# A change to a kernel

A Trainium2 kernel in Tile for eight cores. Each change is traced through the code before it is run; then its result is given, and at the end why.

## The inputs

From the reference program:

~~~python
kernel_name = 'mk_adj_preln_d2_adj_r2_cf1188'
~~~

The reference program's inputs, by name, type and shape, before any split over the cores:

~~~text
x: bfloat16 [2048, 512]
adj: bfloat16 [2048, 2048]
L1_gnn_W: bfloat16 [8, 512, 64]
L1_gnn_a1: bfloat16 [8, 64]
L1_gnn_a2: bfloat16 [8, 64]
L1_gnn_W1: bfloat16 [256, 512]
L1_gnn_b1: bfloat16 [256]
L1_gnn_W2: bfloat16 [128, 256]
L1_gnn_b2: bfloat16 [128]
L1_gnn_W3: bfloat16 [256, 128]
L1_gnn_b3: bfloat16 [256]
L1_gnn_W4: bfloat16 [512, 256]
L1_gnn_b4: bfloat16 [512]
~~~

## The kernel

This version passes the check below.

~~~python
import contextlib
from concourse.libnrt import PhysicalAddress, get_dma_mask_from_physical, logical_to_physical_core_id
from concourse import mybir
import concourse.bass as bass
BF = mybir.dt.bfloat16
F32 = mybir.dt.float32
ALU = mybir.AluOpType
AF = mybir.ActivationFunctionType
AX = mybir.AxisListType
GROUPS = [list(range(8))]
K1 = 8
K2 = 12
P1 = 7
BIG = 1e30
LIMIT = 60.0
NWARM = 18
def input_shard_spec():
    return {}
def kernel(tc, ins, outs):
    nc = tc.nc
    V, A, P, T = nc.vector, nc.scalar, nc.gpsimd, nc.tensor
    x, adj = ins["x"], ins["adj"]
    out = outs[0]
    A.preload_act_table_set("natural_log_exp_and_others")
    def gather(dst, src, i):
        inc = cc.remote_dma_broadcast_einops(dst, src, remote_sem=cc.sems[i], repeat="R p f -> S p R f")
        cc.wait_inc(cc.sems[i], inc, acquire=[dst])
    with contextlib.ExitStack() as es:
        sb = es.enter_context(tc.sbuf_pool(name="sb", bufs=1))
        pt = es.enter_context(tc.psum_pool(name="pt", bufs=2))
        pm = es.enter_context(tc.psum_pool(name="pm", bufs=3))
        pa = es.enter_context(tc.psum_pool(name="pa", bufs=2))
        po = es.enter_context(tc.psum_pool(name="po", bufs=1))
        ident = sb.tile([128, 128], BF, name="ident")
        onesf = sb.tile([128, 128], BF, name="onesf")
        P.memset(onesf[:], 1.0)
        P.affine_select(ident[:], onesf[:], pattern=[[-1, 128]], compare_op=ALU.is_equal, fill=0.0,
                        base=0, channel_multiplier=1)
        stat = sb.tile([128, 8, 4], F32, name="stat")
        zf0 = sb.tile([128, 4096], BF, name="zf0")
        zf1 = sb.tile([128, 4096], BF, name="zf1")
        zf0c = [zf0[:, c * 2048:(c + 1) * 2048].rearrange("p (r f) -> p r f", r=8) for c in range(2)]
        dall = sb.tile([128, 8, 32], F32, name="dall")
        wst = [sb.tile([128, 8, 3, 2, 66], BF, name=f"wst{j}") for j in range(4)]
        cl = sb.tile([128, 8, 128], BF, name="cl")
        P.memset(cl[:], 0.0)
        P.memset(cl[32:33], 1.0)
        fin = [zf0[:].rearrange("p (r f) -> p r f", r=8), zf1[:].rearrange("p (r f) -> p r f", r=8)]
        cc = es.enter_context(tc.collective(replica_groups=GROUPS, sems=12,
                                            shared_outs=[stat[:], zf0[:], zf1[:], dall[:], cl[:], *(w[:] for w in wst)]))
        ET = mybir.EngineType
        es.enter_context(tc.manual_schedule(engines={ET.PE, ET.Activation, ET.DVE, ET.Pool}))
        zeros = sb.tile([128, 512], BF, name="zeros")
        V.memset(zeros[:], 0.0)
        epst = sb.tile([128, 1], F32, name="epst")
        V.memset(epst[:], 1e-5)
        rr = sb.tile([128, 8, 256], BF, name="rr")
        P.memset(rr[:], 0.0)
        P.tensor_scalar(rr[0:8], ident[0:8, 0:8].unsqueeze(2).to_broadcast([8, 8, 256]), -1.0, None, op0=ALU.mult)
        l0_cm = tc.sbuf_pool(name="l0", bufs=1)
        l0 = l0_cm.__enter__()
        row0 = nc.sync.partition_id() * 256
        arow = l0.tile([128, 2, 2048], BF, name="arow")
        acol = l0.tile([128, 16, 256], BF, name="acol")
        xo = sb.tile([128, 2, 512], BF, name="xo")
        xf = l0.tile([128, 16, 512], BF, name="xf")
        nc.sync.dma_start(out=xo[:], in_=x[bass.ds(row0, 256), :].rearrange("(t p) f -> p t f", p=128))
        for q in range(4):
            nc.sync.dma_start(out=arow[:, :, q * 512:(q + 1) * 512],
                              in_=adj[bass.ds(row0, 256), q * 512:(q + 1) * 512].rearrange("(t p) m -> p t m", p=128))
        for q in range(4):
            nc.sync.dma_start(out=acol[:, q * 4:(q + 1) * 4, :],
                              in_=adj[q * 512:(q + 1) * 512, bass.ds(row0, 256)].rearrange("(k p) n -> p k n", p=128))
        def load_x(lo, hi):
            nc.sync.dma_start(out=xf[:, lo:hi, :], in_=x[lo * 128:hi * 128, :].rearrange("(k p) f -> p k f", p=128))
        load_x(0, 4)
        load_x(4, 7)
        o1p = po.tile([128, 2, 256], F32, name="o1p", tag="o1p")
        def warm(n):
            for _ in range(n):
                T.matmul(o1p[:].rearrange("p a n -> p (a n)"), lhsT=zeros[:, 0:128], rhs=zeros[:], start=True, stop=False, skip_group_check=True)
        warm(8)
        st = sb.tile([128, 2, 6], F32, name="st")
        mv = sb.tile([128, 2, 2], F32, name="mv")
        for t in range(2):
            V.bn_stats(st[:, t, :], xo[:, t, :])
            V.bn_aggr(mv[:, t, :], st[:, t, :])
        vare = sb.tile([128, 2], F32, name="vare")
        nmean = sb.tile([128, 2], F32, name="nmean")
        V.tensor_scalar(vare[:], mv[:, :, 1], 1e-5, None, op0=ALU.add)
        sqv = sb.tile([128, 2], F32, name="sqv")
        V.tensor_scalar(nmean[:], mv[:, :, 0], -1.0, None, op0=ALU.mult)
        rsum = sb.tile([128, 2, 5], F32, name="rsum")
        V.memset(rsum[:, :, 4:5], 1.0)
        junk = l0.tile([128, 2, 512], BF, name="junk")
        at = sb.tile([128, 16, 256], BF, name="at")
        sp = l0.tile([128, 16, 256], BF, name="sp")
        rs = sb.tile([128, 2], F32, name="rs")
        tps = []
        degp = pm.tile([128, 2], F32, name="degp", tag="mm")
        T.matmul(degp[:], lhsT=zeros[:, 0:128], rhs=zeros[:, 0:2], start=True, stop=False, skip_group_check=True)
        def sum_cols(q):
            for k in range(q * 4, q * 4 + 4):
                for t in range(2):
                    T.matmul(degp[:, t:t + 1], lhsT=acol[:, k, t * 128:(t + 1) * 128], rhs=onesf[:, 0:1], start=False,
                             stop=k == 15, skip_group_check=True)
        def sum_rows(q):
            A.activation(junk[:, 0, :], arow[:, 0, q * 512:(q + 1) * 512], AF.Copy, scale=0.5, accum_out=rsum[:, 0, q:q + 1])
            V.tensor_scalar(junk[:, 1, :], arow[:, 1, q * 512:(q + 1) * 512], 0.5, 0.0, op0=ALU.mult, op1=ALU.add,
                            accum_out=rsum[:, 1, q:q + 1])
        def turn(q):
            tps.append(pt.tile([128, 4, 256], BF, name="tp", tag="tp"))
            for kk in range(4):
                for t in range(2):
                    k = q * 4 + kk
                    T.transpose(tps[q][:, kk, t * 128:(t + 1) * 128], arow[:, t, k * 128:(k + 1) * 128], ident[:])
        def keep(eng, q):
            (eng.copy if eng is A else eng.tensor_copy)(at[:, q * 4:(q + 1) * 4, :], tps[q][:])
        def add_s(q):
            V.tensor_tensor(sp[:, q * 4:(q + 1) * 4, :], at[:, q * 4:(q + 1) * 4, :], acol[:, q * 4:(q + 1) * 4, :], op=ALU.add)
        sum_rows(0)
        turn(0)
        keep(A, 0)
        sum_rows(1)
        turn(1)
        keep(V, 1)
        sum_rows(2)
        sum_rows(3)
        turn(2)
        sum_cols(0)
        sum_cols(1)
        turn(3)
        sum_cols(2)
        sum_cols(3)
        keep(A, 2)
        V.tensor_reduce(rs[:], rsum[:], axis=AX.X, op=ALU.add)
        A.activation(sqv[:], vare[:], AF.Ln)
        A.activation(sqv[:], sqv[:], AF.Exp, scale=0.5)
        keep(V, 3)
        add_s(0)
        warm(NWARM)
        deg = sb.tile([128, 2], F32, name="deg")
        qq_ = sb.tile([128, 2], F32, name="qq_")
        pay = sb.tile([128, 2, 2], F32, name="pay")
        dinv = sb.tile([128, 2], F32, name="dinv")
        dhal = sb.tile([128, 2], F32, name="dhal")
        V.scalar_tensor_tensor(deg[:], degp[:], 0.5, rs[:], op0=ALU.mult, op1=ALU.add)
        V.scalar_tensor_tensor(qq_[:], deg[:], 1e-30, vare[:], op0=ALU.max, op1=ALU.mult)
        add_s(1)
        A.activation(qq_[:], qq_[:], AF.Ln)
        A.activation(qq_[:], qq_[:], AF.Exp, scale=-0.5)
        V.scalar_tensor_tensor(pay[:, :, 0], deg[:], 0.0, qq_[:], op0=ALU.is_gt, op1=ALU.mult)
        V.tensor_mul(pay[:, :, 1], nmean[:], pay[:, :, 0])
        gather(stat[:], pay[:].rearrange("p t c -> p (t c)"), 0)
        for k in (7, 10, 13):
            V.tensor_copy(xf[:, k, 0:1], pay[:, 0, 0:1])
        add_s(2)
        load_x(7, 10)
        load_x(10, 13)
        load_x(13, 16)
        wsb = sb.tile([128, 4, 8, 64], BF, name="wsb")
        ab = sb.tile([128, 2, 512], BF, name="ab")
        w1 = sb.tile([128, 2, 512], BF, name="w1")
        w2 = sb.tile([128, 256], BF, name="w2")
        w3 = sb.tile([128, 2, 128], BF, name="w3")
        w4 = sb.tile([128, 4, 256], BF, name="w4")
        bb = sb.tile([128, 8], BF, name="bb")
        b4 = sb.tile([128, 512], BF, name="b4")
        for tl in (wsb[:, 0, 0, 0:1], wsb[:, 1, 0, 0:1], wsb[:, 2, 0, 0:1], wsb[:, 3, 0, 0:1], ab[:, 0, 0:1], ab[:, 1, 0:1],
                   w2[:, 0:1], w3[:, 0, 0:1]):
            P.tensor_copy(tl, pay[:, 0, 0:1])
        for kt in range(4):
            nc.sync.dma_start(out=wsb[:, kt], in_=ins["L1_gnn_W"][:, kt * 128:(kt + 1) * 128, :].rearrange("h p d -> p h d"))
        nc.sync.dma_start(out=ab[:, 0, :], in_=ins["L1_gnn_a1"][:, :].flatten().partition_broadcast(128))
        nc.sync.dma_start(out=ab[:, 1, :], in_=ins["L1_gnn_a2"][:, :].flatten().partition_broadcast(128))
        nc.sync.dma_start(out=w2[:], in_=ins["L1_gnn_W2"][:, :])
        nc.sync.dma_start(out=w3[:], in_=ins["L1_gnn_W3"][:, :].rearrange("(t p) f -> p t f", p=128))
        g = l0.tile([128, 16, 512], BF, name="g")
        for k in range(16):
            sc, bi = stat[:, k // 2, (k % 2) * 2:(k % 2) * 2 + 1], stat[:, k // 2, (k % 2) * 2 + 1:(k % 2) * 2 + 2]
            if k in (1, 3, 6, 8, 10, 12, 14):
                A.activation(g[:, k, :], xf[:, k, :], AF.Relu, bias=bi, scale=sc)
                continue
            eng = P if k == 15 else V
            eng.tensor_scalar(g[:, k, :], xf[:, k, :], sc, bi, op0=ALU.mult, op1=ALU.add)
            if k in (0, 2, 15):
                eng.tensor_scalar(g[:, k, :], g[:, k, :], 0.0, None, op0=ALU.max)
            elif k in (5, 9, 13):
                two = g[:, 4:6, :] if k == 5 else g[:, k - 2:k + 1:2, :]
                V.tensor_scalar(two, two, 0.0, None, op0=ALU.max)
            if k == 2:
                add_s(3)
        go = l0.tile([128, 2, 512], BF, name="go")
        V.tensor_mul(dinv[:], sqv[:], pay[:, :, 0])
        V.tensor_scalar(dhal[:], dinv[:], 0.5, None, op0=ALU.mult)
        for t in range(2):
            V.tensor_scalar(go[:, t, :], xo[:, t, :], pay[:, t, 0:1], pay[:, t, 1:2], op0=ALU.mult, op1=ALU.add)
            V.tensor_scalar(go[:, t, :], go[:, t, :], 0.0, dinv[:, t:t + 1], op0=ALU.max, op1=ALU.mult)
        wa = sb.tile([128, 4, 2, 8], BF, name="wa")
        wt = l0.tile([128, 4, 2, 8, 64], BF, name="wt")
        waf = sb.tile([128, 4, 2, 8], F32, name="waf")
        wrep = sb.tile([128, 4, 8, 128], BF, name="wrep")
        def mul_wa(eng, i, c):
            eng.tensor_tensor(wt[:, c, i], wsb[:, c], ab[:, i, :].rearrange("p (h d) -> p h d", h=8), op=ALU.mult)
        def sum_wa(i, c):
            V.tensor_reduce(waf[:, c, i, :], wt[:, c, i], axis=AX.X, op=ALU.add)
        mask = sb.tile([128, 16, 256], BF, name="mask")
        mbias = sb.tile([128, 16 - K2, 256], BF, name="mbias")
        atg = at[:].rearrange("p (r t) n -> p t r n", t=2)
        V.tensor_scalar(mask[:].rearrange("p (t r) n -> p t r n", t=2), atg, 0.0, None, op0=ALU.is_gt)
        V.tensor_scalar(mbias[:], atg[:, 1, K2 - 8:8], 0.0, -BIG, op0=ALU.is_le, op1=ALU.mult)
        zo = [l0.tile([128, 512], BF, name=f"zo{t}") for t in range(2)]
        zps = [pm.tile([128, 512], F32, name="zp", tag="mm") for t in range(2)]
        for t, k in [(t, k) for k in range(8) for t in range(2)] + [(t, k) for t in range(2) for k in range(8, 16)]:
            T.matmul(zps[t][:], lhsT=sp[:, k, t * 128:(t + 1) * 128], rhs=g[:, k, :], start=k == 0, stop=k == 15)
        for t in range(2):
            V.scalar_tensor_tensor(zo[t][:], zps[t][:], dhal[:, t:t + 1], go[:, t, :], op0=ALU.mult, op1=ALU.add)
            if t == 0:
                for c in range(2):
                    gather(zf0c[c], zo[0][:, c * 256:c * 256 + 256], 1 if c == 0 else 10)
            else:
                gather(fin[1], zo[1][:], 2)
                for tl in (w1[:, 0, 0:1], w4[:, 0, 0:1], bb[:, 0:1], bb[:, 2:3], bb[:, 3:4], b4[:, 0:1]):
                    P.tensor_copy(tl, zo[1][:, 0:1])
                nc.sync.dma_start(out=w1[:], in_=ins["L1_gnn_W1"][:, :].rearrange("(t p) f -> p t f", p=128))
                nc.sync.dma_start(out=b4[:], in_=ins["L1_gnn_b4"][:].partition_broadcast(128))
                nc.sync.dma_start(out=w4[:], in_=ins["L1_gnn_W4"][:, :].rearrange("(t p) f -> p t f", p=128))
                nc.sync.dma_start(out=bb[:, 0:2], in_=ins["L1_gnn_b1"][:].rearrange("(t p) -> p t", p=128))
                nc.sync.dma_start(out=bb[:, 2:3], in_=ins["L1_gnn_b2"][:].rearrange("(t p) -> p t", p=128))
                nc.sync.dma_start(out=bb[:, 3:5], in_=ins["L1_gnn_b3"][:].rearrange("(t p) -> p t", p=128))
            for c in (2 * t, 2 * t + 1):
                mul_wa(V, 0, c)
                sum_wa(0, c)
                if t == 0:
                    mul_wa(P, 1, c)
        V.tensor_copy(wa[:, :, 0], waf[:, :, 0])
        P.tensor_copy(wrep[:], wa[:, :, 0, :].unsqueeze(3).to_broadcast([128, 4, 8, 128]))
        for c in range(4):
            if c >= 2:
                mul_wa(V, 1, c)
            sum_wa(1, c)
        V.tensor_copy(wa[:, :, 1], waf[:, :, 1])
        bf32 = sb.tile([128, 5], F32, name="bf32")
        w1t = sb.tile([128, 4, 256], BF, name="w1t")
        w2t = sb.tile([128, 2, 128], BF, name="w2t")
        w3t = sb.tile([128, 256], BF, name="w3t")
        w4t = sb.tile([128, 2, 512], BF, name="w4t")
        tp = pt.tile([128, 4, 128], BF, name="tp2", tag="tp")
        for c in range(2):
            T.transpose(tp[:, c, :], w2[:, c * 128:(c + 1) * 128], ident[:])
            T.transpose(tp[:, 2 + c, :], w3[:, c, :], ident[:])
        A.copy(w2t[:], tp[:, 0:2, :])
        A.copy(w3t[:], tp[:, 2:4, :].rearrange("p a b -> p (a b)"))
        st2 = sb.tile([128, 2, 6], F32, name="st2")
        mv2 = sb.tile([128, 2, 2], F32, name="mv2")
        rs2 = sb.tile([128, 2], F32, name="rs2")
        nb2 = sb.tile([128, 2], F32, name="nb2")
        h2 = sb.tile([128, 2, 512], BF, name="h2")
        h2t = sb.tile([128, 4, 256], BF, name="h2t")
        yps = [pm.tile([128, 512], F32, name="yp", tag="mm") for t in range(2)]
        for t in range(2):
            T.matmul(yps[t][:], lhsT=ident[:], rhs=xo[:, t, :], start=True, stop=False, skip_group_check=True)
        for c in range(2):
            for t in range(2):
                for r in range(8):
                    T.matmul(yps[t][:, c * 256:c * 256 + 256], lhsT=at[:, r * 2, t * 128:(t + 1) * 128], rhs=zf0c[c][:, r, :],
                             start=False, stop=False, skip_group_check=True)
        for t in range(2):
            for r in range(8):
                T.matmul(yps[t][:], lhsT=at[:, r * 2 + 1, t * 128:(t + 1) * 128], rhs=fin[1][:, r, :],
                         start=False, stop=r == 7, skip_group_check=True)
        l0_cm.__exit__(None, None, None)
        at_cm = tc.sbuf_pool(name="att", bufs=1)
        ap_ = at_cm.__enter__()
        wk_cm = tc.sbuf_pool(name="wk", bufs=2)
        wk = wk_cm.__enter__()
        dpt = pm.tile([128, 160], F32, name="dp", tag="mm")
        dp = dpt[:, 0:32].rearrange("p (t h) -> p t h", t=2)
        dtp = dpt[0:8, 32:160]
        rps, wps = {}, {}
        def make_d(t):
            for c in range(4):
                T.matmul(dp[:, t, :], lhsT=h2t[:, c, t * 128:(t + 1) * 128], rhs=wa[:, c].rearrange("p a h -> p (a h)"), start=c == 0, stop=c == 3)
        def make_r(j, ts=(0, 1)):
            if 0 in ts:
                rps[j] = pa.tile([128, 2, 256], F32, name="rp", tag="acc")
            n = slice(ts[0] * 128, ts[-1] * 128 + 128)
            for b in range(2):
                for c in range(4):
                    T.matmul(rps[j][:, b, n], lhsT=wrep[:, c, 2 * j + b, :], rhs=h2t[:, c, n], start=c == 0, stop=c == 3)
        def make_w(g, t):
            if t == 0:
                wps[g] = (pm if g else pt).tile([128, 2, 2, 2, 64], F32, name="wp", tag="mm" if g else "tp")
            for j in range(2):
                for c in range(4):
                    T.matmul(wps[g][:, j, t].rearrange("p a d -> p (a d)"), lhsT=h2t[:, c, t * 128:(t + 1) * 128],
                             rhs=wsb[:, c, g * 4 + j * 2:g * 4 + j * 2 + 2].rearrange("p h d -> p (h d)"), start=c == 0, stop=c == 3)
        def ln_stats(t):
            V.bn_stats(st2[:, t, :], yps[t][:])
            V.bn_aggr(mv2[:, t, :], st2[:, t, :])
            A.activation(rs2[:, t:t + 1], mv2[:, t, 1:2], AF.Ln, bias=epst[:, 0:1])
            A.activation(rs2[:, t:t + 1], rs2[:, t:t + 1], AF.Exp, scale=-0.5)
        def ln_rows(t):
            V.scalar_tensor_tensor(nb2[:, t:t + 1], mv2[:, t, 0:1], -1.0, rs2[:, t:t + 1], op0=ALU.mult, op1=ALU.mult)
            A.activation(h2[:, t, :], yps[t][:], AF.Relu, bias=nb2[:, t:t + 1], scale=rs2[:, t:t + 1])
        def ln_turn(t):
            hp = pt.tile([128, 4, 128], BF, name="tph", tag="tp")
            for c in range(4):
                T.transpose(hp[:, c, :], h2[:, t, c * 128:(c + 1) * 128], ident[:])
            V.tensor_copy(h2t[:, :, t * 128:(t + 1) * 128], hp[:])
        w1p = pa.tile([128, 4, 256], BF, name="w1p", tag="acc")
        w4p = pa.tile([128, 2, 512], BF, name="w4p", tag="acc")
        for c in range(4):
            for t in range(2):
                T.transpose(w1p[:, c, t * 128:(t + 1) * 128], w1[:, t, c * 128:(c + 1) * 128], ident[:])
        ln_stats(0)
        ln_rows(0)
        V.bn_stats(st2[:, 1, :], yps[1][:])
        V.bn_aggr(mv2[:, 1, :], st2[:, 1, :])
        ln_turn(0)
        A.activation(rs2[:, 1:2], mv2[:, 1, 1:2], AF.Ln, bias=epst[:, 0:1])
        A.activation(rs2[:, 1:2], rs2[:, 1:2], AF.Exp, scale=-0.5)
        ln_rows(1)
        V.tensor_copy(w1t[:], w1p[:])
        make_d(0)
        make_r(0, (0,))
        ln_turn(1)
        make_w(0, 0)
        for c in range(2):
            for t in range(4):
                T.transpose(w4p[:, c, t * 128:(t + 1) * 128], w4[:, t, c * 128:(c + 1) * 128], ident[:])
        A.copy(w4t[:], w4p[:])
        make_d(1)
        for c in range(4):
            T.matmul(dtp, lhsT=wa[:, c, 1, :], rhs=h2t[:, c, 128:256], start=c == 0, stop=c == 3)
        clo = sb.tile([8, 128], BF, name="clo")
        dso = sb.tile([128, 2, 16], F32, name="dso")
        vo = sb.tile([128, 2, 8], F32, name="vo")
        co = sb.tile([128, 8], F32, name="co")
        rb = ap_.tile([128, 8, 256], BF, name="rb")
        c2 = ap_.tile([128, 16, 8, 2], BF, name="c2")
        negc = ap_.tile([128, 16, 8], F32, name="negc")
        who = ap_.tile([128, 4, 3, 2, 66], BF, name="who")
        def exp_r(j):
            A.activation(rb[:, 2 * j:2 * j + 2, :], rps[j][:], AF.Exp, scale=-0.8)
            V.tensor_copy(rr[32:33, 2 * j:2 * j + 2, :], rb[32:33, 2 * j:2 * j + 2, :])
        def send_w(j):
            vj = vo[:, :, j * 2:j * 2 + 2].unsqueeze(3)
            V.tensor_tensor(who[:, j, 0:2, :, 0:64], wps[j // 2][:, j % 2], vj.to_broadcast([128, 2, 2, 64]), op=ALU.mult)
            V.tensor_tensor(who[:, j, 2], who[:, j, 1], co[:, j * 2:j * 2 + 2].unsqueeze(2).to_broadcast([128, 2, 66]), op=ALU.mult)
            gather(wst[j][:].rearrange("p r t h d -> p r (t h d)"), who[:, j].rearrange("p t h d -> p (t h d)"), 4 + j)
        V.tensor_copy(dso[:], dp)
        gather(dall[:], dso[:].rearrange("p t h -> p (t h)"), 3)
        V.tensor_scalar(vo[:], dso[:, :, 8:16], 60.0, -60.0, op0=ALU.min, op1=ALU.max)
        A.activation(vo[:], vo[:], AF.Exp, scale=0.2)
        A.activation(clo[:], dtp, AF.Exp, scale=0.8)
        gather(cl[0:8], clo[:], 11)
        A.activation(co[:], dso[:, 1, 8:16], AF.Exp, scale=0.8)
        for j in range(4):
            V.tensor_copy(who[:, j, 0:2, :, 64:66], vo[:, :, j * 2:j * 2 + 2].unsqueeze(3).to_broadcast([128, 2, 2, 2]))
        make_r(0, (1,))
        make_w(0, 1)
        send_w(0)
        exp_r(0)
        for t in range(2):
            A.activation(c2[:, t * 8:t * 8 + 8], dall[:, :, t * 16 + 8:t * 16 + 16].unsqueeze(3).to_broadcast([128, 8, 8, 2]), AF.Exp, scale=0.8)
        V.tensor_scalar(negc[:], c2[:, :, :, 0], -1.0, None, op0=ALU.mult)
        make_r(1)
        make_w(1, 0)
        make_w(1, 1)
        for t in range(2):
            T.matmul(yps[t][:], lhsT=ident[:], rhs=b4[:], start=False, stop=True, skip_group_check=True)
        enct = ap_.tile([128, 4, 256], BF, name="enct")
        accs, ens = {}, {}
        def head(h):
            j, b = h // 2, h % 2
            four = "p k (n two) -> p k n two"
            xd = wk.tile([128, K1, 256], BF, name="xd")
            xa = wk.tile([128, K2 - K1, 256], BF, name="xa")
            qd = wk.tile([128, P1, 256], BF, name="qd", bufs=4)
            qp = wk.tile([128, K2 - P1, 256], BF, name="qp", bufs=4)
            qa = wk.tile([128, 16 - K2, 256], BF, name="qa", bufs=4)
            V.tensor_tensor(xd[:].rearrange(four, two=2),
                            rb[:, h, :].unsqueeze(1).to_broadcast([128, K1, 256]).rearrange(four, two=2),
                            c2[:, 0:K1, h, :].unsqueeze(2).to_broadcast([128, K1, 128, 2]), op=ALU.max)
            if h < 2:
                send_w(h + 1)
            V.tensor_tensor(qd[:], xd[:, 0:P1], mask[:, 0:P1], op=ALU.mult)
            for k in range(K1, K2):
                A.activation(xa[:, k - K1, :], rb[:, h, :], AF.Relu, bias=negc[:, k, h:h + 1])
            P.tensor_tensor(qp[:, 0:K1 - P1], xd[:, P1:K1], mask[:, P1:K1], op=ALU.mult)
            P.tensor_tensor(qp[:, K1 - P1:K2 - P1], xa[:], mask[:, K1:K2], op=ALU.mult)
            for k in range(K2, 16, 2):
                gp = pt.tile([128, 2, 256], F32, name="gp", tag="tp")
                T.matmul(gp[:].rearrange("p a n -> p (a n)"), lhsT=ident[:], rhs=mbias[:, k - K2:k - K2 + 2].rearrange("p a n -> p (a n)"),
                         start=True, stop=False, skip_group_check=True)
                for i in range(2):
                    T.matmul(gp[:, i, :], lhsT=cl[:, k + i - 8, :], rhs=rr[:, h, :], start=False, stop=True, skip_group_check=True)
                A.activation(qa[:, k - K2:k - K2 + 2, :], gp[:], AF.Relu)
            def mm(part):
                if b == 0 and part == 0:
                    accs[j] = pa.tile([128, 2, 2, 65], F32, name="acc", tag="acc")
                    T.matmul(accs[j][:].rearrange("p a t d -> p (a t d)"), lhsT=zeros[:, 0:128], rhs=zeros[:, 0:260], start=True, stop=False, skip_group_check=True)
                acc = accs[j]
                for t in range(2) if part == 0 else ():
                    ns = slice(t * 128, (t + 1) * 128)
                    for k in range(K1, 16):
                        T.matmul(acc[:, b, t, :], lhsT=mask[:, k, ns], rhs=wst[j][:, k % 8, 2, b, 0:65],
                                 start=False, stop=False, skip_group_check=True)
                for t in range(2):
                    for k in [*range(P1), *range(K2, 16)] if part == 0 else range(P1, K2):
                        q, i = (qd, k) if k < P1 else (qp, k - P1) if k < K2 else (qa, k - K2)
                        ns = slice(t * 128, (t + 1) * 128)
                        T.matmul(acc[:, b, t, :], lhsT=q[:, i, ns], rhs=wst[j][:, k % 8, k // 8, b, 0:65],
                                 start=False, stop=k == K2 - 1, skip_group_check=True)
            return mm
        zzs, ees, ens, tps = {}, {}, {}, {}
        far = sb.tile([128, 4], F32, name="far")
        bad = sb.tile([128, 1], BF, name="bad")
        flag = sb.tile([1, 1], mybir.dt.int32, name="flag")
        def check_range():
            V.tensor_reduce(far[:, 0:1], dall[:].rearrange("p r c -> p (r c)"), axis=AX.X, op=ALU.max, apply_absolute_value=True)
        def check_rows():
            V.tensor_reduce(far[:, 1:2], accs[0][:, 0, :, 64], axis=AX.X, op=ALU.min)
            V.tensor_scalar(far[:, 2:3], far[:, 1:2], 0.0, None, op0=ALU.is_le)
            V.scalar_tensor_tensor(bad[:], far[:, 0:1], LIMIT, far[:, 2:3], op0=ALU.is_gt, op1=ALU.add)
        def sum_bad():
            fp = pm.tile([1, 1], F32, name="fp", tag="mm")
            T.matmul(fp[:], lhsT=onesf[:, 0:1], rhs=bad[:], start=True, stop=True)
            V.tensor_copy(flag[:], fp[:])
        def slow_attention(sl):
            identf = sl.tile([128, 128], F32, name="identf")
            onesl = sl.tile([128, 128], F32, name="onesl")
            diag = sl.tile([128, 4, 128], F32, name="diag")
            yes = sl.tile([128, 2048], F32, name="yes")
            no = sl.tile([128, 2048], F32, name="no")
            e = sl.tile([128, 2048], F32, name="e")
            pr = sl.tile([128, 2048], BF, name="pr")
            prt = sl.tile([128, 4, 128], BF, name="prt")
            iv = sl.tile([128, 8, 2, 8], F32, name="iv")
            top = sl.tile([128, 4], F32, name="top")
            zs = sl.tile([128, 64], F32, name="zs")
            es_ = sl.tile([128, 64], F32, name="es_")
            ens_ = sl.tile([128, 2, 64], BF, name="ens_")
            V.tensor_copy(identf[:], ident[:])
            V.memset(onesl[:], 1.0)
            dv = dall[:].rearrange("p r (t c) -> p r t c", t=2)[:, :, :, 8:16]
            V.tensor_scalar(iv[:], dv, 60.0, -60.0, op0=ALU.min, op1=ALU.max)
            A.activation(iv[:], iv[:], AF.Exp, scale=-0.2)
            for t in range(2):
                for q in range(4):
                    mp = pt.tile([128, 4, 128], BF, name="mkp", tag="tp")
                    for kk in range(4):
                        T.transpose(mp[:, kk], mask[:, q * 4 + kk, t * 128:t * 128 + 128], ident[:])
                    V.tensor_copy(yes[:, q * 512:q * 512 + 512], mp[:].rearrange("p a m -> p (a m)"))
                V.tensor_scalar(no[:], yes[:], 1.0, 9e15, op0=ALU.subtract, op1=ALU.mult)
                for h in range(8):
                    j, b = h // 2, h % 2
                    for q in range(4):
                        ep = pt.tile([128, 512], F32, name="ep", tag="tp")
                        for kk in range(4):
                            i = q * 4 + kk
                            V.tensor_scalar(diag[:, kk], identf[:], dv[:, i % 8, i // 8, h:h + 1], None, op0=ALU.mult)
                        T.matmul(ep[:], lhsT=onesl[:], rhs=diag[:].rearrange("p a m -> p (a m)"), start=True, stop=True)
                        V.tensor_scalar(e[:, q * 512:q * 512 + 512], ep[:], dso[:, t, h:h + 1], None, op0=ALU.add)
                    V.scalar_tensor_tensor(e[:], e[:], 0.2, e[:], op0=ALU.mult, op1=ALU.max)
                    V.tensor_tensor(e[:], e[:], yes[:], op=ALU.mult)
                    V.tensor_tensor(e[:], e[:], no[:], op=ALU.add)
                    V.tensor_reduce(top[:, 0:1], e[:], axis=AX.X, op=ALU.max)
                    V.tensor_scalar(e[:], e[:], top[:, 0:1], None, op0=ALU.subtract)
                    A.activation(pr[:], e[:], AF.Exp, accum_out=top[:, 1:2])
                    zp = pa.tile([128, 64], F32, name="zps", tag="acc")
                    for q in range(4):
                        pp = pt.tile([128, 4, 128], BF, name="pp", tag="tp")
                        for kk in range(4):
                            i = q * 4 + kk
                            T.transpose(pp[:, kk], pr[:, i * 128:i * 128 + 128], ident[:])
                            V.tensor_scalar(prt[:, kk], pp[:, kk], iv[:, i % 8, i // 8, h:h + 1], None, op0=ALU.mult)
                            T.matmul(zp[:], lhsT=prt[:, kk], rhs=wst[j][:, i % 8, i // 8, b, 0:64], start=i == 0, stop=i == 15)
                    V.reciprocal(top[:, 2:3], top[:, 1:2])
                    V.tensor_scalar(zs[:], zp[:], top[:, 2:3], None, op0=ALU.mult)
                    V.tensor_scalar(es_[:], zs[:], 0.0, None, op0=ALU.min)
                    A.activation(es_[:], es_[:], AF.Exp)
                    V.scalar_tensor_tensor(ens_[:, b], es_[:], -1.0, zs[:], op0=ALU.add, op1=ALU.max)
                    if b:
                        pe_ = pa.tile([128, 128], BF, name="pe_", tag="acc")
                        T.transpose(pe_[:], ens_[:].rearrange("p a d -> p (a d)"), ident[:])
                        A.copy(enct[:, j, t * 128:t * 128 + 128], pe_[:])
            for o in range(2):
                for j in range(4):
                    T.matmul(o1p[:, o, :], lhsT=w1t[:, j, o * 128:(o + 1) * 128], rhs=enct[:, j, :], start=j == 0, stop=j == 3, skip_group_check=True)
        def norm_a(j):
            acc = accs[j]
            rd = wk.tile([128, 2, 2], F32, name="rd")
            zz = zzs[j] = wk.tile([128, 2, 2, 64], F32, name="zz")
            ee = ees[j] = wk.tile([128, 2, 2, 64], F32, name="ee")
            V.reciprocal(rd[:], acc[:, :, :, 64])
            V.tensor_tensor(zz[:].rearrange("p t a d -> p a t d"), acc[:, :, :, 0:64], rd[:].unsqueeze(3).to_broadcast([128, 2, 2, 64]), op=ALU.mult)
            V.tensor_scalar(ee[:], zz[:], 0.0, None, op0=ALU.min)
        def norm_b(j):
            A.activation(ees[j][:], ees[j][:], AF.Exp)
        def norm_c(j):
            en = ens[j] = wk.tile([128, 2, 2, 64], BF, name="en")
            V.scalar_tensor_tensor(en[:], ees[j][:], -1.0, zzs[j][:], op0=ALU.add, op1=ALU.max)
        def norm_d(j):
            tp = tps[j] = pm.tile([128, 256], BF, name="tpe", tag="mm")
            for t in range(2):
                T.transpose(tp[:, t * 128:(t + 1) * 128], ens[j][:, t].rearrange("p a d -> p (a d)"), ident[:])
        def norm_e(j):
            A.copy(enct[:, j, :], tps[j][:])
        def norm_f(j):
            for o in range(2):
                T.matmul(o1p[:, o, :], lhsT=w1t[:, j, o * 128:(o + 1) * 128], rhs=enct[:, j, :], start=False, stop=j == 3, skip_group_check=True)
        mms = {}
        for h in range(8):
            if h >= 4 and h % 2 == 0:
                norm_b((h - 4) // 2)
            if h >= 6 and h % 2 == 0:
                norm_e((h - 6) // 2)
            mms[h] = head(h)
            if h == 0:
                exp_r(1)
                make_r(2)
                V.tensor_copy(bf32[:], bb[:, 0:5])
            elif h == 1:
                exp_r(2)
                make_r(3)
                send_w(3)
            elif h == 2:
                exp_r(3)
                check_range()
            elif h == 4:
                check_rows()
                sum_bad()
            elif h == 7:
                unsafe = nc.values_load(flag[:], engines=[ET.PE, ET.Activation, ET.DVE], min_val=0, max_val=256)
            if h >= 2:
                mms[h - 2](1)
            if h >= 3 and h % 2:
                norm_a((h - 3) // 2)
            if h >= 1:
                mms[h - 1](0)
            if h >= 5 and h % 2:
                norm_d((h - 5) // 2)
            if h >= 4 and h % 2 == 0:
                norm_c((h - 4) // 2)
            if h >= 6 and h % 2 == 0:
                norm_f((h - 6) // 2)
        norm_e(1)
        mms[6](1)
        norm_f(1)
        norm_b(2)
        norm_c(2)
        mms[7](0)
        norm_d(2)
        mms[7](1)
        norm_e(2)
        norm_f(2)
        norm_a(3)
        norm_b(3)
        norm_c(3)
        norm_d(3)
        norm_e(3)
        norm_f(3)
        wk_cm.__exit__(None, None, None)
        o1 = ap_.tile([128, 2, 256], BF, name="o1")
        o2 = ap_.tile([128, 256], BF, name="o2")
        o3 = ap_.tile([128, 2, 256], BF, name="o3")
        def mlp():
            A.activation(o1[:, 0, :], o1p[:, 0, :], AF.Relu, bias=bf32[:, 0:1])
            V.tensor_scalar(o1[:, 1, :], o1p[:, 1, :], bf32[:, 1:2], 0.0, op0=ALU.add, op1=ALU.max)
            mp = pm.tile([128, 256], F32, name="mp", tag="mm")
            for c in range(2):
                T.matmul(mp[:], lhsT=w2t[:, c, :], rhs=o1[:, c, :], start=c == 0, stop=c == 1)
            A.activation(o2[:, 0:128], mp[:, 0:128], AF.Relu, bias=bf32[:, 2:3])
            V.tensor_scalar(o2[:, 128:256], mp[:, 128:256], bf32[:, 2:3], 0.0, op0=ALU.add, op1=ALU.max)
            for o in range(2):
                mp = pt.tile([128, 256], F32, name="mp", tag="tp")
                T.matmul(mp[:], lhsT=w3t[:, o * 128:(o + 1) * 128], rhs=o2[:], start=True, stop=True)
                if o == 0:
                    A.activation(o3[:, o, :], mp[:], AF.Relu, bias=bf32[:, 3 + o:4 + o])
                else:
                    V.tensor_scalar(o3[:, o, :], mp[:], bf32[:, 3 + o:4 + o], 0.0, op0=ALU.add, op1=ALU.max)
            for t in range(2):
                for c in range(2):
                    T.matmul(yps[t][:], lhsT=o3[:, c, t * 128:(t + 1) * 128], rhs=w4t[:, c, :], start=False, stop=c == 1, skip_group_check=True)
            A.copy(fin[0][:, 0, :], yps[0][:])
            V.tensor_copy(fin[1][:, 0, :], yps[1][:])
        with tc.If(unsafe == 0, preferred_fallthrough_block=True) as usual:
            mlp()
        with usual.Else():
            with tc.sbuf_pool(name="sl", bufs=1) as sl:
                slow_attention(sl)
            mlp()
        orow = out[:, :].rearrange("(r t p) f -> p r t f", p=128, t=2)
        for t in range(2):
            nc.sync.dma_start(out=orow[:, 0, t, :], in_=fin[t][:, 0, :])
        for arm in tc.SwitchCoreId([ET.Pool], n=128):
            node, here, rank = arm.node_id_4, int(arm) % 128, arm.logical % 8
            def physical(r):
                return logical_to_physical_core_id(arm.logical - rank + r, node, trn_type="TRN2")
            root = PhysicalAddress.from_phys(physical(0), node_id=node)
            for t in range(2):
                if rank:
                    cc.remote_dma(fin[t][:, rank, :], fin[t][:, 0, :], remote_sem=cc.sems[8 + t], pid=root.pnc, routing_id=root.rid,
                                  dma_engine_mask=get_dma_mask_from_physical(here, physical(0)))
                else:
                    inc = sum(get_dma_mask_from_physical(physical(r), here).bit_count() for r in range(1, 8))
                    cc.wait_inc(cc.sems[8 + t], inc, acquire=[fin[t][:, 1:8, :]])
        for t in range(2):
            nc.sync.dma_start(out=orow[:, 1:8, t, :], in_=fin[t][:, 1:8, :])
        at_cm.__exit__(None, None, None)
~~~

## The check

Each version is built for the chip and then run in the instruction-level simulator with its race detector on. The run must end, and the outputs must be finite and agree with the reference within bounds. A version can fail by a data race, a semaphore race, a deadlock, NaN or inf, wrong values, a read of memory that it has not written, or a refusal by the build. The simulator fills memory that was never written with NaN and refuses most reads of bytes that still belong to an earlier tile. Tile gives a tile its slot at its first write; tiles of one tag take their slots in the order in which the code first writes them, while other ready work may be reordered; a deadlock over slots is found when the kernel is built.

## Change 1, to the kernel above

~~~diff
--- before.py
+++ after.py
@@ -427,7 +427,7 @@
         def sum_bad():
             fp = pm.tile([1, 1], F32, name="fp", tag="mm")
             T.matmul(fp[:], lhsT=onesf[:, 0:1], rhs=bad[:], start=True, stop=True)
-            V.tensor_copy(flag[:], fp[:])
+            A.copy(flag[:], fp[:])
         def slow_attention(sl):
             identf = sl.tile([128, 128], F32, name="identf")
             onesl = sl.tile([128, 128], F32, name="onesl")
@@ -529,9 +529,6 @@
             elif h == 2:
                 exp_r(3)
                 check_range()
-            elif h == 4:
-                check_rows()
-                sum_bad()
             elif h == 7:
                 unsafe = nc.values_load(flag[:], engines=[ET.PE, ET.Activation, ET.DVE], min_val=0, max_val=256)
             if h >= 2:
@@ -546,6 +543,10 @@
                 norm_c((h - 4) // 2)
             if h >= 6 and h % 2 == 0:
                 norm_f((h - 6) // 2)
+            if h == 4:
+                check_rows()
+            elif h == 5:
+                sum_bad()
         norm_e(1)
         mms[6](1)
         norm_f(1)
~~~

### Trace

1. The diff, in order. Hunk 1: `V.tensor_copy(flag[:], fp[:])` becomes `A.copy(flag[:], fp[:])`; it reads `fp` (pool `pm`, tag "mm", PSUM, [1,1] F32) and writes `flag` (SBUF, int32). Hunk 2 removes `check_rows()` and `sum_bad()` from h == 4, where they ran before `mms[2](1)`. Hunk 3 puts `check_rows()` at the tail of h == 4, after `norm_c(0)`, and `sum_bad()` at the tail of h == 5, after `norm_d(0)`.

2. Hunk 1, operand legality. ScalarE may read PSUM at any dtype on an element boundary, by the Trainium skill's PSUM page, and `flag` lies in SBUF, so the 4-byte PSUM write rule does not bear on it. The value is a small count, stored as int32. One partition, one element: nothing here is illegal.

3. Hunk 3, `check_rows` at the tail of h == 4. It reads `accs[0][:, 0, :, 64]`, from pool `pa`, tag "acc", bufs=2. Are those bytes complete, and still those of `accs[0]`? `accs[0]` is first written by `mms[0](0)` at h == 1 and gets its last matmuls from `mms[1](1)` at h == 3. `accs[1]` is first written by `mms[2](0)` at h == 3. `accs[2]` is first written by `mms[4](0)` at h == 5, after the moved read in code order. So the slot is released after `check_rows`, and `mms[4](0)` on PE waits for the DVE read. That read sits on DVE behind `norm_c(0)`, which needs `norm_b(0)` on Activation at the head of h == 4, which needs `norm_a(0)` at h == 3. No PE instruction of h == 5 is needed for any of these, so this move closes.

4. `far[:, 0:1]` comes from `check_range()` at h == 2 and `far[:, 1:3]` from `check_rows` itself; `bad` is written at h == 4 and read by the matmul at h == 5. `flag` is written before `values_load(flag[:], ...)` at h == 7 in code order. No unwritten read appears.

5. Hunk 3, `sum_bad` at the tail of h == 5: which slot does `fp` get? Tag "mm" of `pm` has bufs=3. First writes in code order: `degp`, `zps[0]`, `zps[1]`, `yps[0]`, `yps[1]`, `dpt`, `wps[1]`, and then the head loop. `yps[0]` and `yps[1]` are still read in `mlp()` (`A.copy(fin[0][:, 0, :], yps[0][:])`), so two slots are held to the end. `dpt` and then `wps[1]` use the third; `wps[1]` is last read by `send_w(3)` at h == 1. One slot therefore circulates during the loop.

6. The old order of that slot: `fp` at h == 4, freed by the DVE copy; then `tps[0]` by `norm_d(0)` at h == 5, freed by `norm_e(0)` at h == 6. The new order: `norm_d(0)` at h == 5 writes `tps[0]` first, and then `sum_bad()` writes `fp`. So the `fp` matmul waits until `tps[0]` is released. Its only reader is `A.copy(enct[:, j, :], tps[j][:])` in `norm_e(0)`, called at h == 6.

7. Does anything put `norm_e(0)` ahead of the wait? The Activation stream across the join reads: the Relus of `head(5)`, then `A.copy(flag[:], fp[:])` at the tail of h == 5, then at h == 6 `norm_b(1)`, `norm_e(0)`, and the Relus of `head(6)`. The kernel enters `tc.manual_schedule(engines={ET.PE, ET.Activation, ET.DVE, ET.Pool})`, which names Activation, so its instructions stay in code order. The Trainium skill's TensorE page gives ACT as strict FIFO as well.

8. The cycle: `A.copy(flag, fp)` waits for the `fp` matmul on PE. That matmul waits for the slot held by `tps[0]`. The slot is freed by `norm_e(0)` on Activation, which stands behind `A.copy(flag, fp)` on the same engine. Could another slot open? Only `yps[0]` or `yps[1]`, and those are released in the tail. Had the copy stayed on DVE, Activation could have reached `norm_e(0)`, since `norm_b(1)` needs only `norm_a(1)`, which precedes the copy on DVE; the two hunks together close the loop.

9. Remaining places: `norm_d(1)` at h == 7 takes the slot after `fp`, and `values_load` waits for `flag`; both lie downstream of the same stall and add no separate fault.

10. Weighing: the cycle does not depend on timing. It follows from one circulating slot, the first-write order `tps[0]` then `fp`, and Activation's code order. A slot deadlock is found when the kernel is built, so it should be met before any value or race. The forecast is a deadlock over the third "mm" slot at h == 5 and 6.

Verdict before the run: it deadlocks (chance of passing: 3 in 100).

### Result

The version deadlocked.

~~~text
concourse.bass_interp.DeadlockException: Deadlock detected!
Tile fp_1109 (needed by I-1110, InstMatmult from kernel.py::429) is waiting for a slot of tag 'mm' of pool 'pm' (bufs=3); all of that tag's slots are held by tpe_1106, yp_464, yp_465.
If the tiles on a line above must be live at the same time, raise bufs= for their tag or give some of them another tag.
Core 0, ins I-1111, InstTensorCopy from kernel.py::430 deadlocked waiting for instruction I-1110, InstMatmult from kernel.py::429 to complete in instruction I-1111
Core 0, ins I-1112, InstActivation from kernel.py::501 deadlocked waiting for instruction I-1111, InstTensorCopy from kernel.py::430 to start in instruction I-1112
Core 0, ins I-1113, InstTensorCopy from kernel.py::510 deadlocked waiting for instruction I-1112, InstActivation from kernel.py::501 to start in instruction I-1113
Core 0, ins I-1121, InstActivation from kernel.py::390 deadlocked waiting for instruction I-1113, InstTensorCopy from kernel.py::510 to start in instruction I-1121
Core 0, ins I-1122, InstActivation from kernel.py::390 deadlocked waiting for instruction I-1121, InstActivation from kernel.py::390 to start in instruction I-1122
Core 0, ins I-1123, InstActivation from kernel.py::390 deadlocked waiting for instruction I-1122, InstActivation from kernel.py::390 to start in instruction I-1123
Core 0, ins I-1126, InstTensorTensor from kernel.py::392 deadlocked waiting for instruction I-1122, InstActivation from kernel.py::390 to complete in instruction I-1126
Core 0, ins I-1126, InstTensorTensor from kernel.py::392 deadlocked waiting for instruction I-1124, InstActivation from kernel.py::390 to complete in instruction I-1126
Core 0, ins I-1126, InstTensorTensor from kernel.py::392 deadloc
~~~

## Trying a fix

Steps 6 to 8 hold: fp_1109 (line 429) needs the slot of tpe_1106 beside yp_464 and yp_465, while I-1113, norm_e's copy, stands behind I-1111, the flag copy (line 430). The message is cut. fp must follow norm_e(0) and precede norm_d(1).

~~~diff
--- before.py
+++ after.py
@@ -546,5 +546,5 @@
             if h == 4:
                 check_rows()
-            elif h == 5:
+            elif h == 6:
                 sum_bad()
         norm_e(1)
~~~

At the tail of h == 6, norm_e(0) already stands ahead of the flag copy on Activation and frees the slot for fp. norm_d(1) at h == 7 then waits only for that copy, which is earlier in code. values_load still follows the write of flag. Remaining risks are the int32 conversion by Activation and a hidden wait, since PE now reaches the fp matmul after norm_f(0); neither shows a cycle. Chance of passing: 92 in 100.

The patched version passed the check.

The run confirms that `fp` written at the tail of h == 6 removes the deadlock, with the move of `check_rows()` and the copy on Activation kept; it was not run on a chip. The patch cures the fault and places the sum one head later than the change did. Two phrases are too strong. "must follow norm_e(0)": a write before `norm_d(0)` would also avoid the cycle. "waits only for that copy": `norm_d(1)` also needs `ens[1]` from `norm_c(1)`.

## Why change 1 failed

A tile of tag "mm" in `pm`, with `bufs=3`, waits at its first write until a slot is released, and when no other slot can open, a release that stands behind the tile's own reader on an engine kept in code order never comes. Here that release is `norm_e(0)`'s copy, behind the copy to `flag` on Activation. The count is in the `pm` line, the order in `manual_schedule`. Before the change `fp` was written at h == 4, ahead of `tps[0]`, and a DVE copy freed it.

On a chip. The build stops while the instructions are being ordered, so no program exists and nothing reaches a chip.

The trace in hindsight. The forecast of a deadlock was right. Steps 5 to 8 decided it, and they hold.

The patched version keeps two parts of the change: the move of `check_rows()` and the copy on Activation. Its pass agrees with step 3, that the move closes, and with step 2, that the copy is legal; neither was run alone. Step 8's remark that a DVE copy at the late place would let Activation reach `norm_e(0)` follows from the code and was not run.

To carry over. When a tile is moved past another first write of its tag, count the slots still free, then check whether the reader that releases the slot's holder is queued, on an engine in code order, behind an instruction that waits for the moved tile: its first write, or a reader of it.
